# A change to a kernel

A Trainium2 kernel in raw Bass. Each change is traced through the code before it is run; then its result is given, and at the end why.

## The inputs

The reference program's inputs, by name, type and shape:

~~~text
x: float32 [12500, 128]
src: int32 [200000]
dst: int32 [200000]
edge_weight: float32 [200000]
L0_gnn_W: float32 [1, 128]
L1_gnn_W_n: float32 [4, 128, 64]
L1_gnn_a_src: float32 [4, 64]
L1_gnn_a_dst: float32 [4, 64]
L1_gnn_mlp_W1: float32 [256, 256]
L1_gnn_mlp_b1: float32 [256]
L1_gnn_mlp_W2: float32 [256, 128]
L1_gnn_mlp_b2: float32 [128]
L2_gnn_W: float32 [128, 128]
L2_gnn_b: float32 [128]
L3_gnn_We1: float32 [257, 128]
L3_gnn_be1: float32 [128]
L3_gnn_We2: float32 [128, 128]
L3_gnn_be2: float32 [128]
L3_gnn_Wu1: float32 [256, 128]
L3_gnn_bu1: float32 [128]
L3_gnn_Wu2: float32 [128, 128]
L3_gnn_bu2: float32 [128]
L3_gnn_gamma: float32 [128]
L3_gnn_beta: float32 [128]
~~~

## The kernel

This version passes the check below. Parts that the changes do not touch are left out, as marked.

~~~python
from contextlib import ExitStack
import concourse.bass as bass
from concourse import mybir
F32 = mybir.dt.float32
BF16 = mybir.dt.bfloat16
I32 = mybir.dt.int32
U8 = mybir.dt.uint8
ALU = mybir.AluOpType
ACT = mybir.ActivationFunctionType
AX = mybir.AxisListType
P = 128
N = 12500
F = 128
E = 200000
H = 4
DH = 64
NT = -(-N // P)
NP = NT * P
NLAST = N - (NT - 1) * P
NB = 16
EB = NB * P
B = -(-E // EB)
ELAST = E - (B - 1) * EB
PAD_NODE = NP - 1
RANKS = NP + 4 * P
TILES = -(-E // P)
GR = -(-TILES // 4)
SIZE = [min(4, TILES - 4 * g) for g in range(GR)]
QB, BASE, REL = 64, 32, 0
DRANKS = NP + 2 * P
BIG = 1.0e30
SEED = 1597463007.0
RING = 8
APART = 6
FETCHED = ([], [NB * b + NB - 1 for b in range(6, 96, APART)])
DEEP = 3
# ... lines 37 to 40 left out
def one_hot(eng, out, iota, index, weight=None):
# ... lines 42 to 44 left out
def prog(nc, a, out, stop=99, debug=False):
    kind = "ExternalOutput" if debug else "Internal"
    def dram(name, shape, dt):
        return nc.dram_tensor(name, shape, dt, kind=kind).ap()
# ... lines 49 to 57 left out
    t2_d = dram("t2_d", (NP, F), F32)
# ... lines 59 to 64 left out
    with ExitStack() as top:
        def sb(name, shape, dt=F32, ctx=top):
            return ctx.enter_context(nc.sbuf_tensor(name, shape, dt))
        iota = sb("iota", [P, P])
        iotap = sb("iotap", [P, 1])
        ident = sb("ident", [P, P])
        ones = sb("ones", [P, P])
        eps = sb("eps", [P, 1])
        gout, dinv, dn = sb("gout", [P, NT], I32), sb("dinv", [P, NT]), sb("dn", [P, NT, 2])
        idx = sb("idx", [P, B, NB])
        lr = sb("lr", [P, B, NB], BF16)
        regs = sb("regs", [P, B * NB], I32)
        s_far = [top.enter_context(nc.semaphore(f"s_far{i}")) for i in range(DEEP)]
# ... lines 78 to 85 left out
        s_g = [top.enter_context(nc.semaphore(f"s_ring{i}")) for i in range(RING)]
        s_in = [top.enter_context(nc.semaphore(f"s_in{i}")) for i in range(3)]
        consts = dict(s_g=s_g, landed=[0] * RING, s_in=s_in, come=[0] * 3, s_far=s_far, far=[0] * DEEP, iota=iota, iotap=iotap, ident=ident, ones=ones, eps=eps,
                      idx=idx, lr=lr, regs=regs, lrf=lrf, hi=hi, lo=lo, wb=wb, num=num)
        d = dict(pen=pen_d, rowpen=rowpen_d, lrrow=lrrow_d, wcol=wcol_d, x=t0_d[:, 0:F],
                 deg=deg_d, lrn=lrn_d, far=far_d, t1=t1_d, t2=t2_d, t3=t3_d, xp=xp_d, bd=bd_d)
        with ExitStack() as ctx:
            acc = sb("acc0", [P, 1, RANKS], F32, ctx)
            with nc.psum_tensor("hist", [NT, P], F32) as hist:
                with ExitStack() as ring:
                    rows = sb("rows0", [P, 32, 4, W0], F32, ring)
                    tables = dict(wcol=wcol_d, pen=pen_d, rowpen=rowpen_d, lrrow=lrrow_d, base=base_d, rel=rel_d, qbase=qbase_d,
                                  t0=t0_d, bd=bd_d, xp=xp_d)
                    prepare(nc, sb, acc, rows, wn, vs, consts, a, tables)
                    if stop <= 0:
                        return
                    for i, n in enumerate((16, 16, 16, 16, 8)):
                        consts["landed"][i] += 16 * n
                    edge_soft(nc, sb, 1, t0_d, acc, hist, dict(consts, rows=rows, src=a["src"]), d)
                    for i, n in enumerate((32, 32, 20, 20, 19)):
                        consts["landed"][i + 3] += 16 * n
                    for k in range(len(FETCHED0)):
                        consts["far"][k % DEEP] += 16 * P
                if debug:
                    dump(nc, acc[:, :, :].rearrange("p a r -> p (a r)"), dram("acc0_d", (P, RANKS), F32))
                if stop <= 1:
                    return
                node0(nc, sb, acc, wn, vs, consts, a, d)
        first.close()
        if stop <= 2:
            return
        big = sb("big", [P, 2, RANKS])
        edge_soft(nc, sb, H, t1_d, big, None, dict(consts, dn=dn, dinv=dinv, gout=gout), d)
        if debug:
            dump(nc, big[:, :, :].rearrange("p a r -> p (a r)"), dram("acc1_d", (P, 2 * RANKS), F32))
        if stop <= 3:
            return
        node1(nc, sb, big, dn, dinv, gout, consts, a, d)
        w = {n: sb(f"w_{n}", shape, dt) for n, shape, dt in (
            ("we", [P, 2, F], F32), ("be", [P, F], F32), ("bet", [P, F], F32), ("wu", [P, 2, F], F32), ("wu2", [P, F], F32),
# ... lines 126 to 133 stand in the diff
        node3(nc, sb, big, gout, w, consts, a, d, out)
def prepare(nc, sb, acc, rows, wn, vs, c, a, d):
    ident, iota, iotap, ones, idx, lr, regs, lrf, hi, lo, wb = (
        c[n] for n in ("ident", "iota", "iotap", "ones", "idx", "lr", "regs", "lrf", "hi", "lo", "wb"))
    full, QT = (B - 1) * EB, NB // 4
    CT, NC = 14, 7
    assert NT == CT * NC and 4 * GX + 4 * CT <= 4 * 32
    flat = rows[:, :, :, :].rearrange("p g t f -> p (g t) f")
    with ExitStack() as ctx:
        def s(name, shape, dt=F32):
            return sb(name, shape, dt, ctx)
        def sem(name):
            return ctx.enter_context(nc.semaphore(name))
        scratch = [acc[0:B, 0, k * EB:(k + 1) * EB] for k in range(6)]
        srci, srcf, dsti, dstf, wrow, hif = scratch
        hii, cum, start, rel = srci, srci, dsti, dstf
        srci, hii, dsti = srci.bitcast(I32), hii.bitcast(I32), dsti.bitcast(I32)
        xw = acc[:, 0, EB:2 * EB].rearrange("p (t f) -> p t f", f=F)
        lof = s("lof", [B, EB])
        ii, ip = s("ii", [P, P], I32), s("ip", [P, 1], I32)
        tri = s("tri", [P, P])
        prevl, nextf = s("prevl", [B, 1], I32), s("nextf", [B, 1], I32)
        pl = s("pl", [B, 2])
        pen = s("pen", [B, NB, P + 1])
        rowpen = s("rowpen", [B, 2, NB])
        bf, off = s("bf", [B, NB]), s("off", [B, 1])
# ... lines 160 to 171 left out
        s_iota, s_made, s_idx, s_off, s_tp, s_ev = (sem(n) for n in ("s_iota", "s_made", "s_idx", "s_off", "s_tp", "s_ev"))
        s_src, s_dst, s_w = c["s_in"]
        s_st, s_rb, s_sc, s_wn = (sem(n) for n in ("s_st", "s_rb", "s_sc", "s_wn"))
        PAD, CONST, SRCF, HL, CUM, REST, BASES = range(1, 8)
        s_x, s_xo = [sem(f"s_x{i}") for i in range(4)], [sem(f"s_xo{i}") for i in range(2)]
        block = ctx.enter_context(nc.Block(no_gpsimd_drain=True))
# ... lines 178 to 193 left out
        def _(e):
            e.iota(ii[:, :], [[1, P]], base=0, channel_multiplier=0).then_inc(s_iota, 1)
            e.iota(ip[:, :], [[1, 1]], base=0, channel_multiplier=1).then_inc(s_iota, 1)
            for g in range(GX):
                b16, q = divmod(g, QT)
                e.wait_ge(s_idx, q + 1)
                for j in range(4):
                    t = 4 * q + j
                    e.indirect_dma_start(rows[:, g, j, 0:F], None, a["x"],
                                         bass.IndirectOffsetOnAxis(ap=idx[:, b16, t:t + 1].bitcast(I32), axis=0)
                                         ).then_inc(c["s_g"][g // 4], 16)
        @block.sync
        def _(e):
# ... lines 207 to 212 left out
            e.dma_start(prevl[1:B - 1, :], x[0:full - EB].rearrange("(b e) -> b e", e=EB)[:, EB - 1:EB],
                        allow_slow_non_contiguous=True).then_inc(s_dst, 16)
            e.dma_start(prevl[B - 1:B, :], x[full - 1:full].rearrange("(b e) -> b e", b=1)).then_inc(s_dst, 16)
            e.dma_start(nextf[0:B - 2, :], x[EB:full].rearrange("(b e) -> b e", e=EB)[:, 0:1],
                        allow_slow_non_contiguous=True).then_inc(s_dst, 16)
# ... lines 218 to 392 left out
def dump(nc, src, dst):
    with nc.semaphore("s_dump" + dst.tensor.name) as s, nc.Block() as block:
# ... lines 395 to 398 left out
def load_values(nc, engine, ap, most):
    _, v = nc.values_load_multi_w_load_instructions(ap, engines=(engine,), min_val=0, max_val=most,
                                                    skip_runtime_bounds_check_because="no rank is above NP")
    return v
def edge_light(nc, sb, mode, table, acc, c, d):
    mlp = mode == "mlp"
    NR, NS, ND, NW = RING, 4, 4, 2
    PE, DVE, SP = mybir.EngineType.PE, mybir.EngineType.DVE, mybir.EngineType.SP
    NQ = NB // 4
    with ExitStack() as ctx:
        def s(name, shape, dt=F32):
            return sb(f"{name}_{mode}", shape, dt, ctx)
        def ps(name, shape):
            return ctx.enter_context(nc.psum_tensor(f"{name}_{mode}", shape, F32))
        def sem(name):
            return ctx.enter_context(nc.semaphore(f"{name}_{mode}"))
        rows = s("rows", [P, NR, 4, F])
        idx, lr, regs = c["idx"], c["lr"], c["regs"]
        lanes = ([], FETCHED[1] if mlp else [])
        lane = {t: (q, k) for q, tiles in enumerate(lanes) for k, t in enumerate(tiles)}
        S = s("S", [P, NS, 4, P])
        zb = s("zb", [P, 512], BF16)
        iop = ps("iop", [P, 3, P])
        pn = [ps(f"pn{i}", [P, 512]) for i in range(2)]
# ... lines 423 to 439 left out
            pw = ps("pw", [P, 4, P])
            s_w, s_dd, s_p, s_pv = sem("s_w"), sem("s_dd"), sem("s_p"), sem("s_pv")
            many = [len(tiles) for tiles in FETCHED]
            fcol, fidx = s("fcol", [P, sum(many)]), s("fidx", [sum(many), P], I32)
            px = ps("px", [P, P])
            s_fx = sem("s_fx")
        flist = c["flist"]
        frow = [s(f"frow{q}", [P, DEEP, F]) for q in range(2)]
        s_far, before = [c["s_in"], c["s_far"]], [list(c["come"]), list(c["far"])]
        s_g, landed = c["s_g"], list(c["landed"])
        s_init, s_S, s_mm, s_add = sem("s_init"), sem("s_S"), sem("s_mm"), sem("s_add")
# ... lines 451 to 459 left out
        def gathered(g):
            return s_g[g % NR], landed[g % NR] + 16 * sum(near(k) for k in range(g % NR, g + 1, NR))
# ... lines 462 to 588 left out
            e.tensor_copy(iop[:, 0, :], c["iota"][:, :])
# ... lines 590 to 592 left out
                e.tensor_copy(iop[:, 2, :], c["bet"][:, :])
# ... lines 594 to 622 left out
                e.tensor_copy(wt["V"][:, :], pw[:, 1, :])
                e.tensor_copy(v9[:, :], pw[0:9, 2, :])
                e.drain().then_inc(s_pv, 1)
                def parts(x, out, n):
                    for i in range(3):
                        e.tensor_copy(out[:, i, :], x)
                        e.drain()
                        if i < 2:
                            e.tensor_tensor(x, x, out[:, i, :], ALU.subtract)
                            e.drain()
                def choose(out, p, m, n):
                    e.tensor_scalar(out, p[:, 0, :], mask[0:n, m:m + 1], None, ALU.mult)
                    for i in (1, 2):
                        e.drain()
                        e.scalar_tensor_tensor(out, p[:, i, :], mask[0:n, m + i:m + i + 1], out, ALU.mult, ALU.add)
                    e.drain()
# ... lines 639 to 642 left out
                e.tensor_copy(wt["v9"][:, :], v9r[:, :])
# ... lines 644 to 648 left out
                    e.tensor_copy(wt["b3"][:, j, :], v9r[0:3, :])
                e.wait_ge(s_p, 3)
                e.tensor_tensor(wt["bu1"][:, :], buc[:, :], pw[:, 0, 0:1], ALU.subtract)
# ... lines 652 to 661 left out
            def hot(g):
                b, q = divmod(g, NQ)
                if g >= NS:
                    e.wait_ge(s_mm, g - NS + 1)
                n = SIZE[g]
                e.tensor_tensor(S[:, g % NS, 0:n, :], iop[:, 0, :].unsqueeze(1).broadcast_to([P, n, P]),
                                lr[:, b, 4 * q:4 * q + n].unsqueeze(2).broadcast_to([P, n, P]),
                                ALU.is_equal).then_inc(s_S, 1)
# ... lines 670 to 685 left out
            def add(g, r0):
                e.drain()
                e.wait_ge(s_mm, g + 1)
                w = acc[:, 1, bass.ds(r0, 4 * P)]
                e.tensor_tensor(w, w, pn[g % 2][:, :], ALU.add).then_inc(s_add, 1)
# ... lines 691 to 734 left out
    NR, NS, LB = 2 * GB, 2 if gat else 4, 8
    AHEAD = NR - 2
    STEPS, ROOT, LEAN = 6, 28, 1 if gat else 0
    count = [TB if gat else min(4 * n, TILES - 4 * f) for f, n in zip(first, sizes)]
    fetched = [min(4 * n, TILES - 4 * f) for f, n in zip(first, sizes)]
    PE, DVE, SP = mybir.EngineType.PE, mybir.EngineType.DVE, mybir.EngineType.SP
    ident, ones, idx, lr, regs = c["ident"], c["ones"], c["idx"], c["lr"] if heads > 1 else c["lrf"], c["regs"]
    with ExitStack() as ctx:
        def s(name, shape, dt=F32):
            return sb(f"{name}_h{heads}", shape, dt, ctx)
        def ps(name, shape):
            return ctx.enter_context(nc.psum_tensor(f"{name}_h{heads}", shape, F32))
        def sem(name):
            return ctx.enter_context(nc.semaphore(f"{name}_h{heads}"))
        rows = s("rows", [P, NR, 4, width]) if gat else c["rows"]
        early = 0 if gat else GX
        lane = {} if gat else {t: k for k, t in enumerate(FETCHED0)}
        S = s("S", [P, NS, 4, P])
        zb = s("zb", [P, 512], BF16)
# ... lines 754 to 757 left out
        col = s("col", [P, 1])
# ... lines 759 to 775 left out
        pn = [ps(f"pn{i}", [P, blocks, 512]) for i in range(2)]
        iop = ps("iop", [P, P + 1])
# ... lines 778 to 805 left out
        s_init, s_chain, s_S, s_sca, s_mm, s_add = (sem(n) for n in ("s_init", "s_chain", "s_S", "s_sca", "s_mm", "s_add"))
# ... lines 807 to 955 left out
            def turn(b, after, out, x):
                e.wait_ge(s_chain, at(b, after))
                n = x.shape[0]
                e.transpose(out, x, ident[0:n, 0:n]).then_inc(s_chain, 1)
# ... lines 960 to 1013 left out
            def place(g, j, r0):
                last_tile = j == SIZE[g] - 1
                for k in range(blocks):
                    last = e.matmul(pn[g % 2][:, k, bass.ds(r0, P)], rows[:, g % NR, j, k * P:(k + 1) * P],
                                    S[:, g % NS, j, :], start=False, stop=last_tile)
                if last_tile:
                    last.then_inc(s_mm, 1)
# ... lines 1021 to 1063 left out
            e.tensor_copy(iop[:, 0:P], c["iota"][:, :])
            e.tensor_copy(iop[:, P:P + 1], c["iotap"][:, 0:1])
# ... lines 1066 to 1215 left out
            def hot(g):
                if g >= NS:
                    e.wait_ge(s_mm, g - NS + 1)
                n = SIZE[g]
                b16, t = divmod(4 * g, NB)
                e.tensor_tensor(S[:, g % NS, 0:n, :], iop[:, 0:P].unsqueeze(1).broadcast_to([P, n, P]),
                                lr[:, b16, t:t + n].unsqueeze(2).broadcast_to([P, n, P]),
                                ALU.is_equal).then_inc(s_S, 1)
# ... lines 1224 to 1234 left out
                e.tensor_scalar(ntri[:, :], c["iota"][0:NT, :], c["iotap"][0:NT, 0:1], None, ALU.is_gt)
                e.tensor_scalar(node[:, :], c["iotap"][0:NT, 0:1].broadcast_to([NT, P]), float(P), None, ALU.mult)
# ... lines 1237 to 1240 left out
                e.tensor_tensor(node[:, :], node[:, :], c["iota"][0:NT, :], ALU.add)
# ... lines 1242 to 1335 left out
UNITS = -(-NT // 4)
def unit(u):
    return 4 * u, min(4, NT - 4 * u)
# ... lines 1339 to 1343 left out
        last = e.bn_aggr(mv[:, j, :], st[:, j, :])
    return last
def scalars(e, dev, mv, rs, nm):
    e.reciprocal(rs, dev)
    e.drain()
    return e.scalar_tensor_tensor(nm, mv, -1.0, rs, ALU.mult, ALU.mult)
def node0(nc, sb, acc, wn, vs, c, a, d):
    ACTE = mybir.EngineType.Activation
    ident = c["ident"]
    with ExitStack() as ctx:
        def s(name, shape, dt=F32):
            return sb(f"n0_{name}", shape, dt, ctx)
        def ps(name, shape):
            return ctx.enter_context(nc.psum_tensor(f"n0_{name}", shape, F32))
        def sem(name):
            return ctx.enter_context(nc.semaphore(f"n0_{name}"))
        U4, NX = [P, 4, F], 5
# ... lines 1361 to 1363 left out
        lr = [s(f"lr{i}", [P, 4 * P], BF16) for i in range(3)]
        Es, Ar, y = [s(f"Es{i}", U4) for i in range(2)], [s(f"Ar{i}", U4) for i in range(2)], [s(f"y{i}", U4) for i in range(2)]
        xT, win = [s(f"xT{i}", U4) for i in range(2)], [s(f"win{i}", U4) for i in range(2)]
# ... lines 1367 to 1369 left out
        st, mv = s("st", [P, 4, 6]), [s(f"mv{i}", [P, 4, 2]) for i in range(2)]
        dev, rs, nm = ([s(f"{x}{i}", [P, 4, 1]) for i in range(2)] for x in ("dev", "rs", "nm"))
        pa, pe, pt = ps("pa", U4), ps("pe", U4), ps("pt", U4)
# ... lines 1373 to 1376 left out
        s_win, s_A, s_Ar, s_Es, s_E, s_y, s_dev, s_rs, s_n, s_T, s_xT, s_H, s_sd, s_tab, s_row = (
            sem(n) for n in ("s_win", "s_A", "s_Ar", "s_Es", "s_E", "s_y", "s_dev", "s_rs", "s_n", "s_T", "s_xT", "s_H", "s_sd", "s_tab", "s_row"))
# ... lines 1379 to 1435 left out
            def turn(u):
                n = unit(u)[1]
                e.wait_ge(s_n, u + 1)
                if u > 0:
                    e.wait_ge(s_xT, u)
                for j in range(n):
                    last = e.transpose(pt[:, j, :], xs[u % NX][:, j, 0:F], ident[:, :])
                last.then_inc(s_T, 1)
# ... lines 1444 to 1473 left out
            def deviate(u):
                n = unit(u)[1]
                e.wait_ge(s_y, u + 1)
                e.activation(dev[u % 2][:, 0:n, :], mv[u % 2][:, 0:n, 1:2], ACT.Sqrt, bias=c["eps"][:, 0:1]).then_inc(s_dev, 1)
# ... lines 1478 to 1486 left out
            def turned(u):
                n = unit(u)[1]
                e.wait_ge(s_T, u + 1)
                if u >= 2:
                    e.wait_ge(s_H, u - 1)
                e.copy(xT[u % 2][:, 0:n, :], pt[:, 0:n, :]).then_inc(s_xT, 1)
            def fill(u):
                n = unit(u)[1]
                e.wait_ge(s_H, u + 1)
                if u >= 2:
                    e.wait_ge(s_o[u % 2], 16 * (u // 2))
                e.copy(tab[u % 2][:, 0:n, 0:W1 - 1], ph[:, 0:n, 0:W1 - 1]).then_inc(s_tab, 1)
# ... lines 1499 to 1525 left out
            def settle(u):
                n = unit(u)[1]
                e.wait_ge(s_E, u + 1)
                if u >= 2:
                    e.wait_ge(s_n, u - 1)
                e.tensor_tensor(y[u % 2][:, 0:n, :], xi[u % 3][:, 0:n, :], pe[:, 0:n, :], ALU.add)
                e.drain()
                moments(e, y[u % 2], st, mv[u % 2], n).then_inc(s_y, 1)
            def scale(u):
                n = unit(u)[1]
                e.wait_ge(s_dev, u + 1)
                scalars(e, dev[u % 2][:, 0:n, :], mv[u % 2][:, 0:n, 0:1], rs[u % 2][:, 0:n, :], nm[u % 2][:, 0:n, :]
                        ).then_inc(s_rs, 1)
# ... lines 1539 to 1570 left out
def node1(nc, sb, big, dn, dinv, gout, c, a, d):
    ident = c["ident"]
    with ExitStack() as ctx:
        def s(name, shape, dt=F32):
            return sb(f"n1_{name}", shape, dt, ctx)
        def ps(name, shape):
            return ctx.enter_context(nc.psum_tensor(f"n1_{name}", shape, F32))
        def sem(name):
            return ctx.enter_context(nc.semaphore(f"n1_{name}"))
        U4, FL = [P, 4, F], [P, 4 * P]
# ... lines 1581 to 1586 left out
        st, mv = s("st", [P, 4, 6]), [s(f"mv{i}", [P, 4, 2]) for i in range(2)]
        dev, rs, nm = ([s(f"{x}{i}", [P, 4, 1]) for i in range(2)] for x in ("dev", "rs", "nm"))
        ph = [ps(f"ph{i}", [P, 2, 4 * P]) for i in range(2)]
        po = [ps(f"po{i}", U4) for i in range(2)]
        pt = [ps(f"pt{i}", U4) for i in range(2)]
        s_w, s_w2 = sem("s_w"), sem("s_w2")
        s_in, come = c["s_in"], list(c["come"])
        s_o = [sem(f"s_o{i}") for i in range(2)]
        s_cc, s_H, s_hid, s_O, s_y, s_dev, s_rs, s_n, s_T, s_self, s_t2 = (
# ... lines 1596 to 1624 left out
        def _(e):
# ... lines 1626 to 1648 left out
            def turn(u):
                n = unit(u)[1]
                e.wait_ge(s_t2, u + 1)
                if u >= 2:
                    e.wait_ge(s_self, u - 1)
                for j in range(n):
                    last = e.transpose(pt[u % 2][:, j, :], t2[u % 2][:, j, :], ident[:, :])
                last.then_inc(s_T, 1)
# ... lines 1657 to 1664 left out
        def _(e):
            def positive(u):
# ... lines 1667 to 1669 left out
                e.activation(cc[u % 2][:, :, 0:n * P], big[:, :, t * P:(t + n) * P], ACT.Relu).then_inc(s_cc, 1)
            def deviate(u):
                n = unit(u)[1]
                e.wait_ge(s_y, u + 1)
                e.activation(dev[u % 2][:, 0:n, :], mv[u % 2][:, 0:n, 1:2], ACT.Sqrt, bias=c["eps"][:, 0:1]).then_inc(s_dev, 1)
            def normal(u):
                t, n = unit(u)
                e.wait_ge(s_rs, u + 1)
                for j in range(n):
                    last = e.activation(big[:, 0, (t + j) * P:(t + j + 1) * P], y[u % 2][:, j, :], ACT.Identity,
                                        scale=rs[u % 2][:, j, :], bias=nm[u % 2][:, j, :])
                last.then_inc(s_n, 1)
            def hide(u):
                n = unit(u)[1] * P
                e.wait_ge(s_H, u + 1)
                if u == 0:
                    e.wait_ge(s_w, 32)
# ... lines 1687 to 1691 left out
            def begin(u):
                t, n = unit(u)
                e.wait_ge(s_T, u + 1)
                e.copy(big[:, 1, t * P:(t + n) * P].rearrange("p (t r) -> p t r", r=P), pt[u % 2][:, 0:n, :]).then_inc(s_self, 1)
# ... lines 1696 to 1708 left out
        def _(e):
            e.wait_ge(s_w2, 32)
            def settle(u):
# ... lines 1712 to 1714 left out
                if u >= 2:
                    e.wait_ge(s_n, u - 1)
# ... lines 1717 to 1721 left out
                moments(e, y[u % 2], st, mv[u % 2], n).then_inc(s_y, 1)
            def scale(u):
                n = unit(u)[1]
                e.wait_ge(s_dev, u + 1)
                scalars(e, dev[u % 2][:, 0:n, :], mv[u % 2][:, 0:n, 0:1], rs[u % 2][:, 0:n, :], nm[u % 2][:, 0:n, :]
                        ).then_inc(s_rs, 1)
            def weigh(u):
                t, n = unit(u)
                e.wait_ge(s_n, u + 1)
                if u >= 2:
                    e.wait_ge(s_T, u - 1)
                    e.wait_ge(s_o[u % 2], 16 * (u // 2))
                e.tensor_tensor(t2[u % 2][:, 0:n, :], big[:, 0, t * P:(t + n) * P].rearrange("p (t f) -> p t f", f=F),
                                dinv[:, t:t + n].unsqueeze(2).broadcast_to([P, n, F]), ALU.mult).then_inc(s_t2, 1)
            for i in range(UNITS + 2):
                if 0 <= i - 2 < UNITS:
                    scale(i - 2)
                if 0 <= i - 1 < UNITS:
                    settle(i - 1)
                if 0 <= i - 2 < UNITS:
                    weigh(i - 2)
    for i in range(3):
        c["come"][i] += 16 * len(range(i, UNITS, 3))
SIZES3 = (1, 2, 3, 3, 3, 3, 3, 3, 2, 2)
CHUNKS = [range(sum(SIZES3[:k]), sum(SIZES3[:k + 1])) for k in range(len(SIZES3))]
LEAD = 2
assert CHUNKS[-1][-1] + 1 == UNITS
def chunk(k):
# ... lines 1750 to 1872 stand in the diff
                n = unit(u)[1]
# ... lines 1874 to 1903 stand in the diff
                v = rows_of(u)
                e.wait_ge(s_zg, u + 1)
# ... lines 1906 to 1925 stand in the diff
        def s(name, shape, dt=F32):
            return sb(f"n3_{name}", shape, dt, ctx)
        def ps(name, shape):
            return ctx.enter_context(nc.psum_tensor(f"n3_{name}", shape, F32))
        def sem(name):
            return ctx.enter_context(nc.semaphore(f"n3_{name}"))
        U4 = [P, 4, F]
        dg = [s(f"dg{i}", [9, 4 * P], BF16) for i in range(3)]
        xT, uT = [s(f"xT{i}", [P, 4 * P]) for i in range(2)], [s(f"uT{i}", [P, 4 * P]) for i in range(2)]
        y, z = [s(f"y{i}", U4) for i in range(12)], [s(f"z{i}", U4) for i in range(12)]
        st = s("st", [P, 2 * NT, 6])
        rs, nm = s("rs", [P, 2 * NT, 1]), s("nm", [P, 2 * NT, 1])
        ve, bits, sq, far, mid, own = (s(x, [P, 8 * max(SIZES3), 1]) for x in ("ve", "bits", "sq", "far", "mid", "own"))
        pt, pu, po = ([ps(f"{x}{i}", [P, 4 * P]) for i in range(2)] for x in ("pt", "pu", "po"))
        s_in, come = c["s_in"], list(c["come"])
        s_o = [sem(f"s_o{i}") for i in range(4)]
        s_T, s_xT, s_U, s_uT, s_O, s_y, s_rs, s_n, s_res = (
            sem(n) for n in ("s_T", "s_xT", "s_U", "s_uT", "s_O", "s_y", "s_rs", "s_n", "s_res"))
        block = ctx.enter_context(nc.Block(no_gpsimd_drain=True))
        def sent(upto):
            i = upto % 12 // 3
            return s_o[i], 16 * sum(unit(k)[1] for k in range(upto + 1) if k % 12 // 3 == i)
        def count(k):
            t0, t1 = tiles(chunk(k))
            return t1 - t0
        def slot(k, second):
# ... lines 1952 to 1959 left out
        def load(e, u):
            t, n = unit(u)
            for k in range(3):
                e.dma_start(dg[u % 3][3 * k:3 * k + 3, 0:n * P].rearrange("k (t p) -> k t p", p=P),
                            d["deg"][t:t + n, :, :].rearrange("t k p -> k t p")).then_inc(s_in[u % 3], 16)
# ... lines 1965 to 1972 left out
        def _(e):
# ... lines 1974 to 1980 left out
            for i in range(4):
                e.wait_ge(s_o[i], 16 * sum(unit(u)[1] for u in range(UNITS) if u % 12 // 3 == i))
        @block.tensor
        def _(e):
            def turn(u):
                t, n = unit(u)
                if u >= 2:
                    e.wait_ge(s_xT, u - 1)
                for j in range(n):
                    last = e.transpose(pt[u % 2][:, j * P:(j + 1) * P], big[:, 0, (t + j) * P:(t + j + 1) * P], ident[:, :])
                last.then_inc(s_T, 1)
            def hidden(u):
# ... lines 1993 to 1999 left out
                e.wait_ge(s_xT, u + 1)
                e.matmul(pu[u % 2][:, 0:n], w["wu"][:, 0, :], xT[u % 2][:, 0:n], start=False, stop=True).then_inc(s_U, 1)
# ... lines 2002 to 2020 left out
        def _(e):
            def turned(u):
                n = unit(u)[1] * P
                e.wait_ge(s_T, u + 1)
                if u >= 2:
                    e.wait_ge(s_U, u - 1)
                e.copy(xT[u % 2][:, 0:n], pt[u % 2][:, 0:n]).then_inc(s_xT, 1)
            def bend(u):
                n = unit(u)[1] * P
                e.wait_ge(s_U, u + 1)
                if u >= 2:
                    e.wait_ge(s_O, u - 1)
                e.activation(uT[u % 2][:, 0:n], pu[u % 2][:, 0:n], ACT.Gelu, bias=w["bu1"][:, 0:1]).then_inc(s_uT, 1)
            def normal(u):
# ... lines 2035 to 2066 left out
        def _(e):
# ... lines 2068 to 2070 left out
            def settle(u):
# ... lines 2072 to 2088 left out
                e.tensor_tensor(v1, v1, w["gam"][:, :].unsqueeze(1).broadcast_to(bc), ALU.mult)
# ... lines 2090 to 2147 left out
    wt = np.ascontiguousarray(np.transpose(np.asarray(inputs["L1_gnn_W_n"]), (2, 0, 1)))
# ... lines 2149 to 2158 left out
~~~

## The check

Each version is built for the chip and then run in the instruction-level simulator with its race detector on. The run must end, and the outputs must be finite and agree with the reference within bounds. A version can fail by a data race, a semaphore race, a deadlock, NaN or inf, wrong values, a read of memory that it has not written, or a refusal by the build. The simulator fills memory that was never written with NaN and refuses most reads of bytes that still belong to an earlier tile. The race detector takes semaphore waits and drains, with what follows from them, as order. Queue order serves between TensorE's matmuls and transposes, except in the row-tile case below; on another engine it does not order a compute instruction's write after an earlier compute instruction's read, whatever the distance. It also counts as data races, when nothing orders them, two engines on one PSUM bank and 32-partition quadrant, reads included; two matmuls from different row tiles of one tiling mode into one bank and quadrant; and two Pool instructions in which different Q7 cores both read or both write the same 16 partitions, the cores being counted from each operand's start partition. A wait on an engine's compute instruction covers its earlier compute instructions. Most reads of SBUF or PSUM bytes last written under another tensor's name are refused, padding included.

## Change 1, to the kernel above

~~~diff
--- before.py
+++ after.py
@@ -126,8 +126,7 @@
             ("gam", [P, F], F32), ("V", [P, F], F32), ("wg", [P, F], F32), ("bg", [P, F], F32), ("bu1", [P, 1], F32), ("v9", [9, F], BF16), ("b3", [3, 4, F], BF16),
             ("one3", [3, P], BF16))}
         consts["flist"] = sb("flist", [33, max(map(len, FETCHED)) * P], I32)
-        edge_light(nc, sb, "sum", t2_d, big, dict(consts, dn=dn, w=w, a=a), d)
-        node2(nc, sb, big, dinv, w, consts, a, d)
+        edge_sum(nc, sb, t2_d, big, dinv, dict(consts, dn=dn, w=w, a=a), d)
         if stop <= 5:
             return
         edge_light(nc, sb, "mlp", t3_d, big, dict(consts, bet=w["bet"], crow=a["L3_gnn_We1"][2 * F:2 * F + 1, :]), dict(d, dst=bd_d))
@@ -1750,123 +1749,197 @@
     return CHUNKS[k] if 0 <= k < len(CHUNKS) else range(0)
 def tiles(units):
     return 4 * units[0] if len(units) else 0, min(NT, 4 * units[-1] + 4) if len(units) else 0
-def node2(nc, sb, big, dinv, w, c, a, d):
-    ident = c["ident"]
+LAST = GR - UNITS + 2
+RUNS = [range(k, min(k + 3, 21)) for k in range(0, 21, 3)] + [range(21, 23), range(23, UNITS)]
+RUN = {u: k for k, run in enumerate(RUNS) for u in run}
+assert 4 * GR - TILES <= 1 and UNITS == 25
+def settled(u):
+    return min(GR, -(-(TILES - NT + min(NT, 4 * u + 4)) // 4))
+def turn_step(u):
+    return RUNS[RUN[u]][-1] + 3 + u - RUNS[RUN[u]][0]
+def edge_sum(nc, sb, table, acc, dinv, c, d):
+    NR, NS = RING, 4
+    PE, DVE = mybir.EngineType.PE, mybir.EngineType.DVE
+    NQ = NB // 4
+    a, wt, ident, idx, lr, regs = c["a"], c["w"], c["ident"], c["idx"], c["lr"], c["regs"]
     with ExitStack() as ctx:
         def s(name, shape, dt=F32):
-            return sb(f"n2_{name}", shape, dt, ctx)
+            return sb(f"{name}_sum", shape, dt, ctx)
         def ps(name, shape):
-            return ctx.enter_context(nc.psum_tensor(f"n2_{name}", shape, F32))
+            return ctx.enter_context(nc.psum_tensor(f"{name}_sum", shape, F32))
         def sem(name):
-            return ctx.enter_context(nc.semaphore(f"n2_{name}"))
+            return ctx.enter_context(nc.semaphore(f"{name}_sum"))
         U4 = [P, 4, F]
+        rows, S, zb = s("rows", [P, NR, 4, F]), s("S", [P, NS, 4, P]), s("zb", [P, 512], BF16)
+        we2, we2T = s("we2", [P, F]), s("we2T", [P, F])
+        be2, be9, betc, buc = s("be2", [P, 1]), s("be9", [P, 9]), s("betc", [P, 1]), s("buc", [P, 1])
+        bu2, be3 = s("bu2", [3, F]), s("be3", [3, F])
+        v9, v9r, v9p = s("v9", [9, F]), s("v9r", [9, F]), s("v9p", [9, 3, F], BF16)
+        mask, degf, deg = s("mask", [9, 6]), s("degf", [NT, P]), s("deg", [NT, 3, P], BF16)
+        many = [len(tiles) for tiles in FETCHED]
+        fcol, fidx, flist = s("fcol", [P, sum(many)]), s("fidx", [sum(many), P], I32), c["flist"]
         z, xT, ta, tb = ([s(f"{x}{i}", U4) for i in range(2)] for x in ("z", "xT", "ta", "tb"))
         st, mv = s("st", [P, 4, 6]), s("mv", [P, NT, 2])
-        rs, nm = s("rs", [P, NT, 1]), s("nm", [P, NT, 1])
-        ve, half, bits, sq = (s(x, [P, 8, 1]) for x in ("ve", "half", "bits", "sq"))
-        pa, pt = [ps(f"pa{i}", U4) for i in range(2)], [ps(f"pt{i}", U4) for i in range(2)]
-        pg = [ps(f"pg{i}", [P, 4, 2, F]) for i in range(2)]
+        dev, rs, nm = s("dev", [P, NT, 1]), s("rs", [P, NT, 1]), s("nm", [P, NT, 1])
+        iop = ps("iop", [P, 2, P])
+        pn = [ps(f"pn{i}", [P, 512]) for i in range(2)]
+        pa, pt = [ps(f"pa{i}", U4) for i in range(2)], ps("pt", U4)
+        pg = ps("pg", [P, 4, 2, F])
+        pw, px = pa[0], iop[:, 1, :]
+        s_w, s_dd, s_p, s_pv, s_fx = sem("s_w"), sem("s_dd"), sem("s_p"), sem("s_pv"), sem("s_fx")
+        s_g, landed = c["s_g"], list(c["landed"])
+        s_init, s_S, s_mm, s_add = sem("s_init"), sem("s_S"), sem("s_mm"), sem("s_add")
         s_o = [sem(f"s_o{i}") for i in range(2)]
-        s_A, s_z, s_zg, s_y, s_rs, s_n, s_T, s_xT, s_G, s_ta, s_tb = (
-            sem(n) for n in ("s_A", "s_z", "s_zg", "s_y", "s_rs", "s_n", "s_T", "s_xT", "s_G", "s_ta", "s_tb"))
+        s_A, s_z, s_zg, s_y, s_dev, s_rs, s_n, s_T, s_xT, s_G, s_ta, s_tb = (
+            sem(n) for n in ("s_A", "s_z", "s_zg", "s_y", "s_dev", "s_rs", "s_n", "s_T", "s_xT", "s_G", "s_ta", "s_tb"))
         block = ctx.enter_context(nc.Block(no_gpsimd_drain=True))
+        turns = {turn_step(u): u for u in range(UNITS)}
+        ends = {run[-1]: k for k, run in enumerate(RUNS)}
+        STEPS = turn_step(UNITS - 1) + 4
+        def gathered(g):
+            return s_g[g % NR], landed[g % NR] + 16 * sum(SIZE[k] for k in range(g % NR, g + 1, NR))
         def rows_of(u):
             t, n = unit(u)
-            return big[:, 0, t * P:(t + n) * P].rearrange("p (t f) -> p t f", f=F)
+            return acc[:, 0, t * P:(t + n) * P].rearrange("p (t f) -> p t f", f=F)
+        def span(run):
+            t0, (t, n) = 4 * run[0], unit(run[-1])
+            return t0, t + n
         @block.sync
         def _(e):
+            row = lambda n, k: a[n].rearrange("(o f) -> o f", o=1).broadcast_to([k, F])
+            col = lambda n: a[n].rearrange("(p o) -> p o", o=1)
+            e.dma_start(we2[:, :], a["L3_gnn_We2"]).then_inc(s_w, 16)
+            e.dma_start(wt["wu"][:, :, :], a["L3_gnn_Wu1"].rearrange("(k p) j -> p k j", p=P)).then_inc(s_w, 16)
+            e.dma_start(wt["we"][:, :, :], a["L3_gnn_We1"][0:2 * F, :].rearrange("(k p) j -> p k j", p=P)).then_inc(s_w, 16)
+            e.dma_start(wt["wu2"][:, :], a["L3_gnn_Wu2"]).then_inc(s_w, 16)
+            e.dma_start(wt["wg"][:, :], a["L2_gnn_W"]).then_inc(s_w, 16)
+            e.dma_start(wt["bg"][:, :], row("L2_gnn_b", P)).then_inc(s_w, 16)
+            for t, n in ((be2, "L3_gnn_be2"), (betc, "L3_gnn_beta"), (buc, "L3_gnn_bu1")):
+                e.dma_start(t[:, :], col(n), allow_slow_non_contiguous=True).then_inc(s_w, 16)
+            for t, n, k in ((wt["be"], "L3_gnn_be1", P), (wt["bet"], "L3_gnn_beta", P), (wt["gam"], "L3_gnn_gamma", P),
+                            (bu2, "L3_gnn_bu2", 3), (be3, "L3_gnn_beta", 3)):
+                e.dma_start(t[:, :], row(n, k)).then_inc(s_w, 16)
+            e.wait_ge(s_fx, 3)
+            e.dma_start(d["far"], fidx[:, :]).then_inc(s_dd, 16)
+            e.wait_ge(s_dd, 16)
+            for q in range(2):
+                if many[q]:
+                    e.dma_start(flist[32 * q:32 * q + 1, 0:many[q] * P],
+                                d["far"][q * many[0]:q * many[0] + many[q], :].rearrange("t e -> (t e)").rearrange("(o x) -> o x", o=1)
+                                ).then_inc(s_dd, 16)
+            listed = 16 + 16 * sum(n > 0 for n in many)
+            e.wait_ge(s_dd, listed)
+            e.wait_ge(s_pv, 3)
+            e.dma_start(d["deg"], deg[:, :, :]).then_inc(s_dd, 16)
+            e.wait_ge(s_dd, listed + 16)
             for u in range(UNITS):
                 t, n = unit(u)
                 e.wait_ge(s_ta, u + 1)
                 e.wait_ge(s_tb, u + 1)
-                for table, tile in ((d["t3"], ta), (d["bd"], tb)):
-                    e.dma_start(table[t * P:(t + n) * P, :].rearrange("(t p) f -> p t f", p=P), tile[u % 2][:, 0:n, :]
+                for out, tile in ((d["t3"], ta), (d["bd"], tb)):
+                    e.dma_start(out[t * P:(t + n) * P, :].rearrange("(t p) f -> p t f", p=P), tile[u % 2][:, 0:n, :]
                                 ).then_inc(s_o[u % 2], 16)
             for i in range(2):
                 e.wait_ge(s_o[i], 32 * len(range(i, UNITS, 2)))
         @block.gpsimd
         def _(e):
-            def clear(u):
+            for g in range(GR):
+                if g >= NR:
+                    e.wait_ge(s_mm, g - NR + 1)
+                b, q = divmod(g, NQ)
+                for j in range(SIZE[g]):
+                    t = 4 * q + j
+                    e.indirect_dma_start(rows[:, g % NR, j, :], None, table,
+                                         bass.IndirectOffsetOnAxis(ap=idx[:, b, t:t + 1].bitcast(I32), axis=0)
+                                         ).then_inc(s_g[g % NR], 16)
+            for u in range(UNITS):
                 t, n = unit(u)
                 e.wait_ge(s_A, u + 1)
-                e.memset(big[:, 1, t * P:(t + n) * P], 0.0)
-            def inverse(k):
-                u = min(2 * k + 1, UNITS - 1)
-                t0, t1 = 8 * k, min(NT, 8 * k + 8)
-                n = t1 - t0
-                y, v, h, q = rs[:, t0:t1, :], ve[:, 0:n, :], half[:, 0:n, :], sq[:, 0:n, :]
-                e.wait_ge(s_y, u + 1)
-                e.tensor_scalar(v, mv[:, t0:t1, 1:2], 1e-5, None, ALU.add)
-                e.drain()
-                e.tensor_copy(bits[:, 0:n, :], v.bitcast(I32))
-                e.tensor_scalar(h, v, -0.5, None, ALU.mult)
-                e.drain()
-                e.tensor_scalar(y.bitcast(I32), bits[:, 0:n, :], -0.5, SEED, ALU.mult, ALU.add)
-                for _ in range(3):
-                    e.drain()
-                    e.tensor_tensor(q, y, y, ALU.mult)
-                    e.drain()
-                    e.tensor_tensor(q, q, h, ALU.mult)
-                    e.drain()
-                    e.tensor_scalar(q, q, 1.5, None, ALU.add)
-                    e.drain()
-                    e.tensor_tensor(y, y, q, ALU.mult)
-                e.drain()
-                e.tensor_tensor(q, mv[:, t0:t1, 0:1], y, ALU.mult)
-                e.drain()
-                e.tensor_scalar(nm[:, t0:t1, :], q, -1.0, None, ALU.mult)
-                e.drain().then_inc(s_rs, 1)
-            for k in range(-(-UNITS // 2)):
-                inverse(k)
-            for u in range(UNITS):
-                clear(u)
+                e.memset(acc[:, 1, t * P:(t + n) * P], 0.0)
             e.drain()
         @block.tensor
         def _(e):
+            e.wait_ge(s_init, 1)
+            e.wait_ge(s_fx, 1)
+            e.transpose(px[0:sum(many), :], fcol[:, :], ident[:, :]).then_inc(s_fx, 1)
+            e.wait_ge(s_w, 16 * 14)
+            e.transpose(pw[:, 0, :], we2[:, :], ident[:, :])
+            e.transpose(pw[0:NT, 3, :], c["dn"][:, :, 0], ident[:, :]).then_inc(s_p, 1)
+            e.wait_ge(s_pv, 1)
+            e.matmul(pw[:, 1, :], we2T[:, :], wt["wu"][:, 1, :], start=True, stop=True)
+            e.matmul(pw[0:9, 2, :], be9[:, :], wt["wu"][:, 1, :], start=True, stop=True).then_inc(s_p, 1)
+            e.wait_ge(s_pv, 2)
+            e.matmul(pw[:, 0, 0:1], wt["wu"][:, 0, :], betc[:, :], start=True, stop=True).then_inc(s_p, 1)
+            def place(g, r0):
+                if g >= 2:
+                    e.wait_ge(s_add, g - 1)
+                e.matmul(pn[g % 2][:, :], zb[:, 0:P], zb[:, :], start=True, stop=False)
+                e.wait_ge(s_S, g + 1)
+                sg, ng = gathered(g)
+                e.wait_ge(sg, ng)
+                for j in range(SIZE[g]):
+                    last = e.matmul(pn[g % 2][:, bass.ds(r0[j], P)], rows[:, g % NR, j, :], S[:, g % NS, j, :],
+                                    start=False, stop=(j == SIZE[g] - 1))
+                last.then_inc(s_mm, 1)
             def project(u):
                 t, n = unit(u)
+                e.wait_ge(s_add, settled(u))
+                if u == 0:
+                    e.wait_ge(s_pv, 4)
                 if u >= 2:
                     e.wait_ge(s_z, u - 1)
                 for j in range(n):
-                    last = e.matmul(pa[u % 2][:, j, :], big[:, 1, (t + j) * P:(t + j + 1) * P], w["wg"][:, :], start=True, stop=True)
+                    last = e.matmul(pa[u % 2][:, j, :], acc[:, 1, (t + j) * P:(t + j + 1) * P], wt["wg"][:, :], start=True, stop=True)
                 last.then_inc(s_A, 1)
             def turn(u):
                 t, n = unit(u)
                 e.wait_ge(s_n, u + 1)
-                if u >= 2:
-                    e.wait_ge(s_xT, u - 1)
+                if u >= 1:
+                    e.wait_ge(s_xT, u)
                 for j in range(n):
-                    last = e.transpose(pt[u % 2][:, j, :], big[:, 0, (t + j) * P:(t + j + 1) * P], ident[:, :])
+                    last = e.transpose(pt[:, j, :], acc[:, 0, (t + j) * P:(t + j + 1) * P], ident[:, :])
                 last.then_inc(s_T, 1)
-            def table(u):
+            def fill(u):
                 n = unit(u)[1]
                 e.wait_ge(s_xT, u + 1)
-                if u >= 2:
-                    e.wait_ge(s_ta, u - 1)
-                    e.wait_ge(s_tb, u - 1)
+                if u >= 1:
+                    e.wait_ge(s_ta, u)
+                    e.wait_ge(s_tb, u)
                 for j in range(n):
-                    last = e.matmul(pg[u % 2][:, j, :, :].rearrange("p k f -> p (k f)"), xT[u % 2][:, j, :],
-                                    w["we"][:, :, :].rearrange("p k f -> p (k f)"), start=True, stop=True)
+                    last = e.matmul(pg[:, j, :, :].rearrange("p k f -> p (k f)"), xT[u % 2][:, j, :],
+                                    wt["we"][:, :, :].rearrange("p k f -> p (k f)"), start=True, stop=True)
                 last.then_inc(s_G, 1)
-            project(0)
-            for i in range(UNITS + 5):
-                if i + 1 < UNITS:
-                    project(i + 1)
-                if 0 <= i - 5 < UNITS:
-                    table(i - 5)
-                if 0 <= i - 4 < UNITS:
-                    turn(i - 4)
+            def after(step):
+                if step < UNITS:
+                    project(step)
+                if step - 2 in turns:
+                    fill(turns[step - 2])
+                if step - 1 in turns:
+                    turn(turns[step - 1])
+            for g in range(GR):
+                b, q = divmod(g, NQ)
+                if q == 0:
+                    r0 = load_values(nc, PE, regs[REL:REL + 1, b * NB:(b + 1) * NB], 3 * P)
+                place(g, r0[4 * q:4 * q + 4])
+                if g >= LAST:
+                    after(g - LAST)
+            for step in range(GR - LAST, STEPS):
+                after(step)
         @block.scalar
         def _(e):
             def bend(u):
                 n = unit(u)[1]
                 e.wait_ge(s_z, u + 1)
                 e.activation(z[u % 2][:, 0:n, :], z[u % 2][:, 0:n, :], ACT.Gelu).then_inc(s_zg, 1)
+            def deviate(k):
+                t0, t1 = span(RUNS[k])
+                e.wait_ge(s_y, RUNS[k][-1] + 1)
+                e.activation(dev[:, t0:t1, :], mv[:, t0:t1, 1:2], ACT.Sqrt, bias=c["eps"][:, 0:1]).then_inc(s_dev, 1)
             def normal(u):
                 t, n = unit(u)
-                e.wait_ge(s_rs, u // 2 + 1)
+                e.wait_ge(s_rs, RUN[u] + 1)
                 for j in range(t, t + n):
-                    v = big[:, 0, j * P:(j + 1) * P]
+                    v = acc[:, 0, j * P:(j + 1) * P]
                     last = e.activation(v, v, ACT.Identity, scale=rs[:, j, :], bias=nm[:, j, :])
                 last.then_inc(s_n, 1)
             def turned(u):
@@ -1874,30 +1947,103 @@
                 e.wait_ge(s_T, u + 1)
                 if u >= 2:
                     e.wait_ge(s_G, u - 1)
-                e.copy(xT[u % 2][:, 0:n, :], pt[u % 2][:, 0:n, :]).then_inc(s_xT, 1)
+                e.copy(xT[u % 2][:, 0:n, :], pt[:, 0:n, :]).then_inc(s_xT, 1)
             def fill(u):
                 n = unit(u)[1]
                 e.wait_ge(s_G, u + 1)
                 if u >= 2:
                     e.wait_ge(s_o[u % 2], 32 * (u // 2))
-                e.copy(ta[u % 2][:, 0:n, :], pg[u % 2][:, 0:n, 0, :]).then_inc(s_ta, 1)
-            for i in range(UNITS + 5):
-                if 0 <= i - 5 < UNITS:
-                    turned(i - 5)
-                if 0 <= i - 4 < UNITS:
-                    normal(i - 4)
-                if i < UNITS:
-                    bend(i)
-                if 0 <= i - 5 < UNITS:
-                    fill(i - 5)
+                e.copy(ta[u % 2][:, 0:n, :], pg[:, 0:n, 0, :]).then_inc(s_ta, 1)
+            for step in range(STEPS):
+                if step - 1 in turns:
+                    turned(turns[step - 1])
+                if step in turns:
+                    normal(turns[step])
+                if step < UNITS:
+                    bend(step)
+                if step - 2 in turns:
+                    fill(turns[step - 2])
+                if step - 2 in ends:
+                    deviate(ends[step - 2])
         @block.vector
         def _(e):
+            e.tensor_copy(iop[:, 0, :], c["iota"][:, :])
+            e.memset(zb[:, :], 0.0)
+            e.drain().then_inc(s_init, 1)
+            for q in [q for q in range(2) if many[q]]:
+                f0, f1 = q * many[0], q * many[0] + many[q]
+                b0 = FETCHED[q][0] // NB
+                e.tensor_scalar(fcol[:, f0:f1], idx[:, b0:b0 + APART * (many[q] - 1) + 1:APART, NB - 1].bitcast(I32), float(F * 4), None, ALU.mult)
+            e.drain().then_inc(s_fx, 1)
+            e.wait_ge(s_fx, 2)
+            e.tensor_copy(fidx[:, :], px[0:sum(many), :])
+            e.drain().then_inc(s_fx, 1)
+            e.wait_ge(s_w, 16 * 14)
+            e.tensor_copy(be9[:, :], be2[:, :].broadcast_to([P, 9]))
+            e.wait_ge(s_p, 1)
+            e.tensor_copy(we2T[:, :], pw[:, 0, :])
+            e.tensor_copy(degf[:, :], pw[0:NT, 3, :])
+            e.drain().then_inc(s_pv, 1)
+            e.memset(wt["one3"][:, :], 1.0)
+            p9 = c["iotap"][0:9, 0:1]
+            e.tensor_scalar(mask[:, 0:1], p9, 3.0, None, ALU.is_lt)
+            e.tensor_scalar(mask[:, 2:3], p9, 6.0, None, ALU.is_ge)
+            for i in range(3):
+                e.tensor_scalar(mask[:, 3 + i:4 + i], p9, float(i), None, ALU.is_equal)
+            e.drain()
+            e.tensor_tensor(mask[:, 1:2], mask[:, 0:1], mask[:, 2:3], ALU.add)
+            e.drain()
+            e.tensor_scalar(mask[:, 1:2], mask[:, 1:2], -1.0, 1.0, ALU.mult, ALU.add)
+            e.wait_ge(s_p, 2)
+            e.tensor_copy(wt["V"][:, :], pw[:, 1, :])
+            e.tensor_copy(v9[:, :], pw[0:9, 2, :])
+            e.drain().then_inc(s_pv, 1)
+            def parts(x, out, n):
+                for i in range(3):
+                    e.tensor_copy(out[:, i, :], x)
+                    e.drain()
+                    if i < 2:
+                        e.tensor_tensor(x, x, out[:, i, :], ALU.subtract)
+                        e.drain()
+            def choose(out, p, m, n):
+                e.tensor_scalar(out, p[:, 0, :], mask[0:n, m:m + 1], None, ALU.mult)
+                for i in (1, 2):
+                    e.drain()
+                    e.scalar_tensor_tensor(out, p[:, i, :], mask[0:n, m + i:m + i + 1], out, ALU.mult, ALU.add)
+                e.drain()
+            parts(degf[:, :], deg, NT)
+            e.drain().then_inc(s_pv, 1)
+            parts(v9[:, :], v9p, 9)
+            choose(v9r[:, :], v9p, 0, 9)
+            e.tensor_copy(wt["v9"][:, :], v9r[:, :])
+            e.tensor_tensor(bu2[:, :], bu2[:, :], be3[:, :], ALU.subtract)
+            e.drain()
+            parts(bu2[:, :], v9p[0:3, :, :], 3)
+            choose(v9r[0:3, :], v9p[0:3, :, :], 3, 3)
+            for j in range(4):
+                e.tensor_copy(wt["b3"][:, j, :], v9r[0:3, :])
+            e.wait_ge(s_p, 3)
+            e.tensor_tensor(wt["bu1"][:, :], buc[:, :], pw[:, 0, 0:1], ALU.subtract)
+            e.drain().then_inc(s_pv, 1)
+            def hot(g):
+                b, q = divmod(g, NQ)
+                if g >= NS:
+                    e.wait_ge(s_mm, g - NS + 1)
+                n = SIZE[g]
+                e.tensor_tensor(S[:, g % NS, 0:n, :], iop[:, 0, :].unsqueeze(1).broadcast_to([P, n, P]),
+                                lr[:, b, 4 * q:4 * q + n].unsqueeze(2).broadcast_to([P, n, P]),
+                                ALU.is_equal).then_inc(s_S, 1)
+            def add(g, r0):
+                e.drain()
+                e.wait_ge(s_mm, g + 1)
+                w = acc[:, 1, bass.ds(r0, 4 * P)]
+                e.tensor_tensor(w, w, pn[g % 2][:, :], ALU.add).then_inc(s_add, 1)
             def message(u):
                 t, n = unit(u)
                 e.wait_ge(s_A, u + 1)
                 for j in range(n):
                     last = e.scalar_tensor_tensor(z[u % 2][:, j, :], pa[u % 2][:, j, :], dinv[:, t + j:t + j + 1],
-                                                  w["bg"][:, :], ALU.mult, ALU.add)
+                                                  wt["bg"][:, :], ALU.mult, ALU.add)
                 last.then_inc(s_z, 1)
             def settle(u):
                 t, n = unit(u)
@@ -1906,20 +2052,42 @@
                 e.tensor_tensor(v, z[u % 2][:, 0:n, :], v, ALU.add)
                 e.drain()
                 moments(e, v, st, mv[:, t:t + n, :], n).then_inc(s_y, 1)
+            def scale(k):
+                t0, t1 = span(RUNS[k])
+                e.wait_ge(s_dev, k + 1)
+                scalars(e, dev[:, t0:t1, :], mv[:, t0:t1, 0:1], rs[:, t0:t1, :], nm[:, t0:t1, :]).then_inc(s_rs, 1)
             def fill(u):
                 n = unit(u)[1]
                 e.wait_ge(s_ta, u + 1)
                 if u >= 2:
                     e.wait_ge(s_o[u % 2], 32 * (u // 2))
-                e.tensor_tensor(tb[u % 2][:, 0:n, :], pg[u % 2][:, 0:n, 1, :], w["be"][:, :].unsqueeze(1).broadcast_to([P, n, F]),
+                e.tensor_tensor(tb[u % 2][:, 0:n, :], pg[:, 0:n, 1, :], wt["be"][:, :].unsqueeze(1).broadcast_to([P, n, F]),
                                 ALU.add).then_inc(s_tb, 1)
-            for i in range(UNITS + 6):
-                if i < UNITS:
-                    message(i)
-                if 0 <= i - 1 < UNITS:
-                    settle(i - 1)
-                if 0 <= i - 6 < UNITS:
-                    fill(i - 6)
+            def after(step):
+                if step < UNITS:
+                    message(step)
+                if 0 <= step - 1 < UNITS:
+                    settle(step - 1)
+                if step - 3 in turns:
+                    fill(turns[step - 3])
+                if step - 2 in ends:
+                    scale(ends[step - 2])
+            hot(0)
+            for i in range(GR + 1):
+                if i + 1 < GR:
+                    hot(i + 1)
+                g = i - 1
+                if g >= 0:
+                    if g % 16 == 0:
+                        r0 = load_values(nc, DVE, regs[QB:QB + 1, g:min(g + 16, GR)], NP)
+                    add(g, r0[g % 16])
+                if LAST <= i < GR:
+                    after(i - LAST)
+            for step in range(GR - LAST, STEPS):
+                after(step)
+            e.drain()
+    for g in range(GR):
+        c["landed"][g % NR] += 16 * SIZE[g]
 def node3(nc, sb, big, gout, w, c, a, d, out):
     ident = c["ident"]
     with ExitStack() as ctx:
~~~

### Trace

1. The hunks, in order.
- Hunk 1: `edge_light(..., "sum", ...)` and `node2` become one call, `edge_sum`, on `t2_d`, `big` and `dinv`.
- Hunk 2, helpers: `LAST`, `RUNS`, `RUN`, `settled` and `turn_step` are new.
- Hunk 2, allocations: one block takes rows, S, setup tiles, z/xT/ta/tb and mv/dev/rs/nm. In PSUM it takes `iop`, two `pn`, two `pa`, one `pt` and a two-bank `pg`; `pw` aliases `pa[0]` and `px` is `iop[:, 1, :]`. It also builds the dicts `turns` and `ends`.
- Hunk 2, sync: 14 loads on `s_w`, the far list and deg on `s_dd`, stores on `s_o`.
- Hunk 2, gpsimd: gathers, then memsets of `acc[:, 1]`; the old Newton inverse is gone.
- Hunk 2, tensor: setup, `place`, `project`, `turn`, `fill`.
- Hunk 3, scalar: `deviate` per run, the steps driven by `turns`.
- Hunks 3 and 4, vector: setup, `hot`, `add`, `message`, `settle`, `scale`, `fill`; at the end `landed` grows.

2. Sizes. NT = 98, TILES = 1563, GR = 391, the last SIZE is 3, UNITS = 25. `4 * GR - TILES` = 1, so the assert holds. LAST = 391 - 25 + 2 = 368.

3. Does PSUM fit and stay within rules? The banks are iop 1, pn 2, pa 2, pt 1, pg 2, which makes exactly 8. `iop` is 1 KiB, and the passing `edge_light` also allocates `iop` before 2 KiB `pn` tensors that each take one matmul bank. `node1` fills 8 banks too. In SBUF, the new block is about 49 KiB: rows 16, S 8, eight 2 KiB tiles 16, and about 9 of small ones. `node3` takes at least 24 + 24 + 8 KiB beside the same `big` and `w`, so the space is there.

4. Does the aliasing collide? For `px`: DVE fills `iop[:, 0, :]` and drains into `s_init`. PE waits `s_init` 1 and `s_fx` 1, then transposes. DVE waits `s_fx` 2 before reading, and PE writes that bank no more. For `pw = pa[0]`: `s_p` 1, `s_pv` 1, `s_p` 2, `s_pv` 2, `s_p` 3 and `s_pv` 4 alternate PE and DVE. `project(0)` waits `s_pv` 4. Closed.

5. Are the setup counts right? `s_w`: 6 + 3 + 5 = 14 loads, as `16 * 14` demands. `many` = [0, 15], `listed` = 32, and deg brings `s_dd` to 48 = `listed + 16`. The weights V, v9, b3, one3 and bu1 are written here for the mlp call. `parts` and `choose` drain between dependent operations.

6. Does `project` read finished sums? `settled(0)` = ceil(1469 / 4) = 368, `settled(22)` = 390, and `settled(23)` and `settled(24)` give 391. PE calls `after(0)` behind `place(368)`. DVE runs `add(367)` at i = 368, then `message(0)`, so `s_add` 368 arrives. At step 22 (g = 390), `add(389)` gives 390. At step 23 DVE has run `add(390)` at i = 391. For random destinations the base of group 368 is near rank 11776, far from unit 0's columns. If every one of the 12500 nodes has an edge, the base is in any case at least 532. The memset of a unit waits `s_A`. This part runs.

7. Slot reuse in the tail. `pa[u % 2]` waits `s_z` u - 1. The single `pt` waits `s_xT` u. `pg` waits `s_ta` and `s_tb` at u. ACT and DVE both read the pg banks, but DVE's `fill` waits `s_ta` u + 1, so the reads are in order. `message(u)` overwrites the z that `settle(u - 2)` read; the drain inside `settle(u - 2)` lies between. ta and tb wait `s_o` 32 * (u // 2), and both stores of u - 2 make that up.

8. The schedule, first trips. `RUNS[0]` = 0..2. `turn_step(0)` = 2 + 3 + 0 = 5, and units 1 and 2 give 6 and 7. `RUNS[1]` = 3..5 gives 8, 9, 10. `ends[2]` = 0 puts `deviate(0)` and `scale(0)` at step 4; `settle(2)` was at step 3. `normal(0)` comes at step 5, `turn(0)` and `turned(0)` at 6, the fills on PE and ACT at 7, on DVE at 8. These waits are all met.

9. The schedule, last runs. Is `turn_step` one-to-one where the run length changes from 3 to 2? `RUNS[6]` = range(18, 21), whose last is 20: `turn_step(18)` = 23, `turn_step(19)` = 24, `turn_step(20)` = 20 + 3 + 2 = 25. `RUNS[7]` = range(21, 23), whose last is 22: `turn_step(21)` = 22 + 3 + 0 = 25, `turn_step(22)` = 26. `RUNS[8]` = 23, 24 gives 27 and 28. Both 20 and 21 claim step 25.

10. What does the dict do? `turns = {turn_step(u): u for u in range(UNITS)}` keeps the later key, so `turns[25]` = 21 and unit 20 is in no step. `normal(20)`, `turn(20)`, `turned(20)` and all three `fill(20)` are never emitted. The dict has 24 entries, and no assert compares it with UNITS.

11. The semaphore values. After step 24 ACT has issued `normal(0)` to `normal(19)`, so `s_n` = 20. At step 25 it runs `turned(19)`, then `normal(21)`: `s_rs` 8 is wanted, and `scale(7)` comes on DVE at step 24. `s_n` becomes 21. At step 26 PE reaches `turn(turns[25])` = `turn(21)`, which has `e.wait_ge(s_n, u + 1)`, that is 22. ACT at step 26 starts with `turned(21)`, which waits `s_T` >= 22, while `s_T` is 20 after `turn(19)`. `normal(22)`, which could raise `s_n` to 22, stands behind that wait on ACT's queue.

12. Can anything else raise them? `s_n` is incremented only in ACT's `normal`, and `s_T` only in PE's `turn`. PE holds for ACT and ACT holds for PE. Sync also stops at u = 20 with `e.wait_ge(s_ta, 21)`, since `s_ta` stays at 20. DVE stops later in `fill(21)` at `s_ta` 22. No engine can move.

13. Remaining places. Gathers reuse a rows slot after `s_mm` g - 7, and `gathered` sums SIZE with `landed`, which the last lines update in the shared list. `scalars` drains between the reciprocal and its use. No race was found on the way to step 26.

14. Weighing. The collision at step 25 is fixed by the Python constants and holds on every schedule. Nothing earlier in the trace stops the build or races. The forecast is a hang at unit 21, with PE waiting on `s_n` 22 and ACT on `s_T` 22.

Verdict before the run: it deadlocks (chance of passing: 2 in 100).

### Result

The version deadlocked.

~~~text
DeadlockException: Deadlock detected!
simulate(): machine quiescent with 6 timeline(s) still parked — deadlock:
  Core 0: ACT waits for PE, PE waits for ACT.
  Core 0: ACT is stuck at I-121935 (EventSemaphore, just before kernel.py:1950): s_T_sum (Sem223) is 20 and must be >= 22. PE I-121605 (Matmult, kernel.py:1900) would add 1, but comes 4 instructions after I-121601, where PE is stuck; 3 more instructions would add to it.
  Core 0: PE is stuck at I-121601 (EventSemaphore, just before kernel.py:1900): s_n_sum (Sem222) is 21 and must be >= 22. ACT I-121941 (Activation, kernel.py:1943) would add 1, but comes 5 instructions after I-121935, where ACT is stuck; 2 more instructions would add to it.
  Core 0: PL is stuck at I-127706 (EventSemaphore, just after kernel.py:1858): barrier_Pool_Activation_PE_DVE_SP_gather (Sem96) is 0 and must be >= 4. ACT I-127698 (EventSemaphore, just before kernel.py:526) would add 1, but comes 31 instructions after I-121935, where ACT is stuck; 11 more instructions would add to it.
  Core 0: SP is stuck at I-103422 (EventSemaphore, just before kernel.py:1840): s_ta_sum (Sem226) is 19 and must be >= 20. ACT I-121944 (TensorCopy, kernel.py:1956) would add 1, but comes 7 instructions after I-121935, where ACT is stuck; 4 more instructions would add to it.
  Core 0: DVE is stuck at I-127670 (Reciprocal, kernel.py:1346): s_dev_sum (Sem220) is 8 and must be >= 9. ACT I-121946 (Activation, kernel.py:1937) would add 1, but comes 8 instructions after I-121935, where ACT is stuck.
~~~

## Trying a fix

Steps 9 to 11 found it: `turn_step` gives 20 and 21 step 25, hence ACT's `s_T_sum` 20 against 22 and PE's `s_n_sum` 21 against 22. Step 12 misplaces SP and DVE: they stop at `s_ta_sum` 19 and `s_dev_sum` 8. `turn_step` must rise strictly.

~~~diff
--- before.py
+++ after.py
@@ -1757,5 +1757,5 @@
     return min(GR, -(-(TILES - NT + min(NT, 4 * u + 4)) // 4))
 def turn_step(u):
-    return RUNS[RUN[u]][-1] + 3 + u - RUNS[RUN[u]][0]
+    return max(RUNS[RUN[v]][-1] + 3 + u - v for v in range(u + 1))
 def edge_sum(nc, sb, table, acc, dinv, c, d):
     NR, NS = RING, 4
~~~

The maximum makes each unit's step at least one above its predecessor's. Units 0 to 20 keep theirs; 21 to 24 take 26 to 29, so `turns` has 25 entries. `scale(7)` and `scale(8)` stay at 24 and 26, ahead of their `normal` calls. `STEPS` becomes 33, and DVE's last `fill` is at 32. No storage or semaphore is added. What remains is a second fault in the tail or the later mlp call that the hang hid. Chance of passing: 88 in 100.

The patched version passed the check.

The run confirms that 25 distinct, rising keys end the hang and that the tail and the later mlp call pass too; the patched version was not run on a chip. The patch cures the fault: unit 20 gets its turn, fills and stores. Units 21 to 24 come one step later than the change placed them and `STEPS` grows from 32 to 33; the grouping by run stays.

## Why change 1 failed

A dict comprehension keeps one value per key, while `turn`, `turned` and the three `fill` functions each wait for a count of `u + 1`, so each unit needs its own step, in order. Before the change `node2` tested offsets such as `0 <= i - 4 < UNITS`, which reach each unit once.

The deciding rule comes from the code's own wait values. A chip would hang too (not run): the Trainium skill's "Debugging Trainium Hangs" counts unsatisfiable semaphore waits as a cause.

The trace in hindsight. The forecast was right, and by the true cause. Step 9 decided it by computing `turn_step` across the change of run length; steps 10 and 11 carry it to the hang.

Step 12 is false in two places. "since `s_ta` stays at 20": ACT's last fill is `fill(18)`, so it stays at 19, and SP stops at u = 19, not at "u = 20". "DVE stops later in `fill(21)` at `s_ta` 22": at step 26 DVE passes `fill(18)` and stops in `scale(8)`.

Step 1 misplaces `deviate`: it is defined in hunk 2, and hunk 3 holds only its call. Step 5 is wrong in "for the mlp call": of `w` that call is handed only `w["bet"]`, while `node3` takes `w` and reads `bu1`. Step 6 rests on the input's destinations. The first result settles that build and setup went through; the patched version settles races under the checker.

To carry over. When a loop is rescheduled through a dict keyed by a computed step, compute the keys on both sides of each change in group length and check that there are as many keys as units and that they rise with the unit, since a lost or misplaced unit leaves waits that count `u + 1` short.
